# A change to a kernel

A Trainium2 kernel in raw Bass for eight cores. Each change is traced through the code before it is run; then its result is given, and at the end why.

## The inputs

From the reference program:

~~~python
kernel_name = 'mk_xattn_ffn_d1_seqx_r2_94c7ef'
~~~

The reference program's inputs, by name, type and shape, before any split over the cores:

~~~text
x: float32 [16, 224, 512]
ctx_1024: float32 [16, 750, 512]
mask_BxS2_ik0: int32 [16, 750]
L0_xattn_Wq: float32 [512, 512]
L0_xattn_bq: float32 [512]
L0_xattn_Wk: float32 [512, 512]
L0_xattn_bk: float32 [512]
L0_xattn_Wv: float32 [512, 512]
L0_xattn_bv: float32 [512]
L0_xattn_Wo: float32 [512, 512]
L0_xattn_bo: float32 [512]
L0_ffn_w_gate: float32 [2048, 512]
L0_ffn_w_up: float32 [2048, 512]
L0_ffn_w_down: float32 [512, 2048]
~~~

## The kernel

This version passes the check below. Parts that the changes do not touch are left out, as marked.

~~~python
from contextlib import ExitStack, contextmanager
import concourse.bass as bass
from concourse import mybir
ALU = mybir.AluOpType
ACT = mybir.ActivationFunctionType
AX = mybir.AxisListType
F32 = mybir.dt.float32
F32R = mybir.dt.float32r
BF16 = mybir.dt.bfloat16
I16 = mybir.dt.int16
I32 = mybir.dt.int32
CORES = 8
P = 128
BATCH, SQ, SK, H = 16, 224, 750, 512
B = BATCH // CORES
NH, HD = 16, 32
INNER = 2048
KC, IC = H // P, INNER // P
TOK = B * SQ
QT = SQ // 2
TILES = TOK // QT
WIN = 192
CH = WIN // 2
KEYS = B * WIN
STARTS = [SK - WIN, SK - 2 * WIN, SK - 3 * WIN, 0]
OVERLAP = 4 * WIN - SK
NWIN = len(STARTS)
PRODUCTS = ((0, 0), (0, 1), (1, 0))
QUADS = NH // 4
UNITS = B * QUADS
PARTS = 3
SCALE = HD ** -0.5
MASKED = -(2.0 ** 100)
MAGIC = 12582912.0
EPS = 1e-5
NBLK = INNER // 512
FREE = INNER * H // P
CHUNKS = 4
CF = FREE // CHUNKS
FFN_WEIGHTS = ("gate", "up", "down")
HALF = INNER // 2
def at_least(eng, sem, value):
    if value > 0:
        eng.wait_ge(sem, value)
def rows_of(j):
    return slice(j * HD, (j + 1) * HD)
@contextmanager
def cleared_semaphores(nc, tag):
    taken = []
    def sem(name):
        taken.append(nc.alloc_semaphore(name=tag + name))
        return taken[-1]
    yield sem
    nc.all_engine_barrier()
    nc.clear_and_free_semaphores(taken)
    nc.all_engine_barrier()
class Ternary:
    def __init__(self, nc, c, d, ctx):
        sem = lambda n: ctx.enter_context(nc.semaphore("t_" + n))
        self.nc, self.c, self.d = nc, c, d
        self.loaded = [[sem(f"loaded{m}_{k}") for k in range(CHUNKS)] for m in range(3)]
        self.summed, self.totalled, self.mean_chain = sem("summed"), sem("totalled"), sem("mean_chain")
        self.inverted, self.rounded = sem("inverted"), sem("rounded")
        self.scaled = [sem(f"scaled{k}") for k in range(CHUNKS)]
        self.done = [[sem(f"done{m}_{k}") for k in range(CHUNKS)] for m in range(3)]
    def raw(self, m, k):
        return self.c["raw"][m % 2][:, k * CF:(k + 1) * CF]
    def load(self, sp, m, k):
        if m == 2:
            sp.wait_ge(self.done[0][k], 1)
        sp.dma_start(self.raw(m, k), self.d[FFN_WEIGHTS[m]][:, k * CF:(k + 1) * CF]).then_inc(self.loaded[m][k], 16)
    def magnitude(self, act, m, k, junk):
        at_least(act, self.summed, CHUNKS * m + k)
        act.wait_ge(self.loaded[m][k], 16)
        self.nc.scalar.activation(junk, self.raw(m, k), ACT.Abs,
                                  accum_out=self.c["part"][:, m, k:k + 1]).then_inc(self.summed, 1)
    def total_of(self, m):
        return self.c["bank"][6][:, 480 + CHUNKS * m:480 + CHUNKS * (m + 1)]
    def total(self, pe, m):
        pe.wait_ge(self.summed, CHUNKS * (m + 1))
        self.nc.tensor.matmul(self.total_of(m), self.c["ones"][:], self.c["part"][:, m, :], start=True, stop=True,
                              skip_group_check=True).then_inc(self.totalled, 1)
    def mean(self, dve, m):
        c, nc = self.c, self.nc
        dve.wait_ge(self.totalled, m + 1)
        nc.vector.tensor_reduce(c["wsum"][:, m:m + 1], self.total_of(m), AX.X, ALU.add).then_inc(self.mean_chain, 1)
        dve.wait_ge(self.mean_chain, 2 * m + 1)
        nc.vector.tensor_scalar(c["wmean"][:, m:m + 1], c["wsum"][:, m:m + 1], 1.0 / (INNER * H), 1e-5,
                                ALU.mult, ALU.max).then_inc(self.mean_chain, 1)
        dve.wait_ge(self.mean_chain, 2 * m + 2)
        nc.vector.reciprocal(c["winv"][:, m:m + 1], c["wmean"][:, m:m + 1]).then_inc(self.inverted, 1)
    def integers(self, act, m, k):
        act.wait_ge(self.inverted, m + 1)
        self.nc.scalar.activation(self.chunk(m, k).bitcast(I16), self.raw(m, k), ACT.Copy,
                                  scale=self.c["winv"][:, m:m + 1]).then_inc(self.scaled[k], 1)
    def signs(self, dve, m, k):
        dve.wait_ge(self.scaled[k], 1)
        t = self.chunk(m, k)
        self.nc.vector.tensor_scalar(t, t.bitcast(I16), -1.0, 1.0, ALU.max, ALU.min).then_inc(self.done[m][k], 1)
    def ternary(self, dve, m, k):
        t, nth = self.chunk(m, k), CHUNKS * m + k + 1
        dve.wait_ge(self.inverted, m + 1)
        self.nc.vector.tensor_scalar(t.bitcast(I16), self.raw(m, k), self.c["winv"][:, m:m + 1], 1.0,
                                     ALU.mult, ALU.min).then_inc(self.rounded, 1)
        dve.wait_ge(self.rounded, nth)
        self.nc.vector.tensor_scalar(t, t.bitcast(I16), -1.0, None, ALU.max).then_inc(self.done[m][k], 1)
    def ready(self, pe, m):
        for k in range(CHUNKS):
            pe.wait_ge(self.done[m][k], 1)
    def chunk(self, m, k):
        return self.flat(m)[:, k * CF:(k + 1) * CF]
    def flat(self, m):
        return self.c[FFN_WEIGHTS[m]].rearrange("p a n -> p (a n)")
class Ffn:
    CA, CB = 7, 8
    def __init__(self, nc, c, d, tern, ctx, tile):
        sem = lambda n: ctx.enter_context(nc.semaphore("m_" + n))
        self.nc, self.c, self.d, self.tern, self.att = nc, c, d, tern, None
        room = c["raw"][1][0:QT]
        take = lambda at, n: room[:, at:at + n]
        self.h = take(0, INNER)
        self.sl = [take(INNER + i * 512, 512) for i in range(2)]
        self.hq = [take(INNER + 1024 + i * INNER // 2, INNER // 2).bitcast(BF16) for i in range(2)]
        self.y = [take(2 * INNER + 1024 + i * H, H) for i in range(2)]
        at = 2 * INNER + 1024 + 2 * H
        self.hi = take(at + IC * QT // 2, INNER // 2).bitcast(I16)
        self.hqT = c["raw"][1][:, at:at + IC * QT // 2].bitcast(BF16).rearrange("p (k t) -> p k t", t=QT)
        spare = c["late_x"]
        self.xn = spare[0:QT, 0:H]
# ... lines 130 to 138 left out
        self.hmax, self.hclip, self.hs = tile("hmax", [QT, NBLK + 1], F32), tile("hclip", [QT, 1], F32), tile("hs", [QT, 2], F32)
        bank = c["bank"]
        self.pT, self.pX, self.pG, self.pU, self.pD = bank[6], bank[7], bank[0:2], bank[2:4], bank[5]
        self.pH, self.pH0, self.pH1 = (bank[i].bitcast(BF16).rearrange("p (k t) -> p k t", t=P) for i in (4, 6, 7))
        self.turned_x = self.pT.bitcast(BF16)[:, 0:KC * QT].rearrange("p (c t) -> p c t", c=KC)
        self.a_ready = sem("a_ready")
# ... lines 145 to 154 left out
    def store(self, sp):
        for t in range(TILES - 1):
            sp.wait_ge(self.y_ready, t + 1)
            sp.dma_start(self.d["out"][t * QT:(t + 1) * QT, :], self.y[t % 2]).then_inc(self.y_stored[t % 2], 16)
        self.store_last(sp, 0)
    def all_stored(self, sp):
        sp.wait_ge(self.y_stored[0], 16 * TILES // 2)
        sp.wait_ge(self.y_stored[1], 16 * (TILES // 2 + 1))
    def store_last(self, eng, g):
        eng.wait_ge(self.y_ready, TILES + g)
        at = slice(g * H // 2, (g + 1) * H // 2)
        eng.dma_start(self.d["out"][(TILES - 1) * QT:TILES * QT, at], self.y[(TILES - 1) % 2][:, at]).then_inc(self.y_stored[1], 16)
    def biased(self, pool, t):
        pool.wait_ge(self.c["bo_loaded"], 16)
        pool.wait_ge(self.c["normed"], TILES)
        self.nc.gpsimd.tensor_tensor(self.x1[t], self.x1[t], self.c["bo"][0:QT, :], ALU.add).then_inc(self.x_biased, 1)
    def power(self, pool, t):
        pool.wait_ge(self.veps_ready, t + 1)
        pool.wait_ge(self.x_biased, TILES)
        self.nc.gpsimd.tensor_tensor(self.rstd[:], self.veps[:], self.c["half"][0:QT, 0:1], ALU.pow).then_inc(self.rstd_ready, 1)
    def project(self, pe, t):
        pe.wait_ge(self.c["wo_loaded"], 16)
        if self.att:
            pe.wait_ge(self.att["o_taken"], QUADS if t < 2 else UNITS)
        at_least(pe, self.x1_ready, t)
        for k in range(KC):
            ins = self.nc.tensor.matmul(self.pX[0:QT, :], self.c["oT"][:, k, t * QT:(t + 1) * QT], self.c["wo"][:, k, :],
                                        start=(k == 0), stop=(k == KC - 1))
        ins.then_inc(self.a_ready, 1)
    def turn_x(self, pe, t):
        pe.wait_ge(self.xq_ready, t + 1)
        at_least(pe, self.xq_placed, t)
        pe.wait_ge(self.tern.mean_chain, 5)
        for k in range(KC):
            ins = self.nc.tensor.transpose(self.turned_x[:, k, :], self.xq[t % 2][:, k * P:(k + 1) * P], self.c["ident_bf"][0:QT, 0:QT])
        ins.then_inc(self.xq_turned, 1)
    def gate_up(self, pe, t, n):
        if n == 0:
            pe.wait_ge(self.xq_placed, t + 1)
        if t == 0 and n == 0:
            self.tern.ready(pe, 1)
            if self.att:
                pe.wait_ge(self.att["p_ready"], 2 * UNITS)
        at_least(pe, self.h_ready, NBLK * t + n - 1)
        for pout, w in ((self.pG, self.c["gate"]), (self.pU, self.c["up"])):
            for k in range(KC):
                ins = self.nc.tensor.matmul(pout[n % 2][0:QT, :], self.xqT[t % 2][:, k, :], w[:, k, n * 512:(n + 1) * 512],
                                       start=(k == 0), stop=(k == KC - 1))
        ins.then_inc(self.gu_ready, 1)
    def hidden_bank(self, t, g):
        return (self.pH, self.pH0)[g if t == TILES - 1 else 0]
    def turn_h(self, pe, t, g):
        pe.wait_ge(self.hq_ready, 2 * t + g + 1)
        if g == 0 or t == TILES - 1:
# ... lines 209 to 212 left out
            if self.att:
                pe.wait_ge(self.att["o_taken"], UNITS)
        else:
            pe.wait_ge(self.h_placed, 2 * t + 1)
        for k in range(8):
            at = (8 * g + k) * P
            out = self.pH1 if (t, g) == (TILES - 1, 0) and k >= 4 else self.hidden_bank(t, g)
            ins = self.nc.tensor.transpose(out[:, k, 0:QT], self.hq[t % 2][:, at:at + P], self.c["ident_bf"][0:QT, 0:QT])
        ins.then_inc(self.h_turned, 1)
    def down(self, pe, t):
        if t == 0:
            self.tern.ready(pe, 2)
        pe.wait_ge(self.h_placed, 2 * t + 2)
        at_least(pe, self.y_ready, t)
        for k in range(IC):
            ins = self.nc.tensor.matmul(self.pD[0:QT, :], self.hqT[:, k, :], self.c["down"][:, k, :], start=(k == 0), stop=(k == IC - 1))
        ins.then_inc(self.d_ready, 1)
    def down_last(self, pe):
# ... lines 231 to 233 left out
        for part in range(2):
            pe.wait_ge(self.h_placed, 2 * t + part + 1)
            pe.wait_ge(self.h_rest_placed, 1)
            for g, out in enumerate((self.pD, self.pG[0])):
                for k in range(part * IC // 2, (part + 1) * IC // 2):
                    ins = self.nc.tensor.matmul(out[0:QT, 0:H // 2], self.hqT[:, k, :], self.c["down"][:, k, g * H // 2:(g + 1) * H // 2],
                                                start=(k == 0), stop=(k == IC - 1))
                if part == 1:
                    ins.then_inc(self.d_ready, 1)
    def place_x(self, act, t):
        act.wait_ge(self.xq_turned, t + 1)
        at_least(act, self.gu_ready, NBLK * (t - 1))
        self.nc.scalar.activation(self.xqT[t % 2], self.turned_x, ACT.Copy).then_inc(self.xq_placed, 1)
    def silu(self, act, t, n):
        act.wait_ge(self.gu_ready, NBLK * t + n + 1)
        at_least(act, self.h_ready, NBLK * t + n - 1)
        self.nc.scalar.activation(self.sl[n % 2], self.pG[n % 2][0:QT, :], ACT.Silu, scale=self.gu[t][:, 0:1]).then_inc(self.sl_ready, 1)
    def place_h(self, act, t, g):
        act.wait_ge(self.h_turned, 2 * t + g + 1)
        if g == 0:
            at_least(act, self.d_ready, t)
        self.nc.scalar.activation(self.hqT[:, 8 * g:8 * g + 8, :], self.hidden_bank(t, g)[:, :, 0:QT], ACT.Copy).then_inc(self.h_placed, 1)
    def place_first(self, act):
        act.wait_ge(self.h_turned, 2 * TILES - 1)
        act.wait_ge(self.d_ready, TILES - 1)
        self.nc.scalar.activation(self.hqT[:, 0:4, :], self.pH[:, 0:4, 0:QT], ACT.Copy).then_inc(self.h_placed, 1)
    def place_second(self, dve):
        dve.wait_ge(self.h_turned, 2 * TILES - 1)
        dve.wait_ge(self.d_ready, TILES - 1)
        self.nc.vector.tensor_copy(self.hqT[:, 4:8, :], self.pH1[:, 4:8, 0:QT]).then_inc(self.h_rest_placed, 1)
    def scale_h(self, act, t, g):
        act.wait_ge(self.chain_b, self.CB * t + self.CB)
        self.nc.scalar.activation(self.hi[:, g * HALF:(g + 1) * HALF], self.h[:, g * HALF:(g + 1) * HALF], ACT.Copy,
                                  scale=self.hs[:, 1:2]).then_inc(self.h_scaled[g], 1)
    def residual(self, dve, t):
        dve.wait_ge(self.a_ready, t + 1)
        dve.wait_ge(self.x_biased, t + 1)
        self.nc.vector.tensor_tensor(self.x1[t], self.pX[0:QT, :], self.x1[t], ALU.add).then_inc(self.x1_ready, 1)
    def moments(self, dve, t):
        dve.wait_ge(self.x1_ready, t + 1)
        self.nc.vector.bn_stats(self.stats[:], self.x1[t])
        self.nc.vector.drain()
        self.nc.vector.bn_aggr(self.mv[:], self.stats[:]).then_inc(self.chain_a, 1)
        dve.wait_ge(self.chain_a, self.CA * t + 1)
        self.nc.vector.tensor_scalar(self.veps[:], self.mv[:, 1:2], EPS, None, ALU.add).then_inc(self.veps_ready, 1)
    def scaled(self, dve, t):
        dve.wait_ge(self.rstd_ready, t + 1)
        self.nc.vector.tensor_scalar(self.xn, self.x1[t], self.mv[:, 0:1], self.rstd[:], ALU.subtract, ALU.mult).then_inc(self.chain_a, 1)
        dve.wait_ge(self.chain_a, self.CA * t + 2)
        self.nc.vector.tensor_reduce(self.amax[:], self.xn, AX.X, ALU.max, apply_absolute_value=True).then_inc(self.chain_a, 1)
# ... lines 284 to 297 left out
    def gated(self, dve, t, n):
        if n in (0, 2):
            at_least(dve, self.hq_ready, 2 * t - 1 + n // 2 if t else 0)
        dve.wait_ge(self.sl_ready, NBLK * t + n + 1)
        self.nc.vector.tensor_tensor(self.h[:, n * 512:(n + 1) * 512], self.sl[n % 2], self.pU[n % 2][0:QT, :], ALU.mult).then_inc(self.h_ready, 1)
    def largest(self, dve, t, n):
        dve.wait_ge(self.h_ready, NBLK * t + n + 1)
        self.nc.vector.tensor_reduce(self.hmax[:, n:n + 1], self.h[:, n * 512:(n + 1) * 512], AX.X, ALU.max,
                                apply_absolute_value=True).then_inc(self.chain_b, 1)
# ... lines 307 to 318 left out
    def quantised_h(self, dve, t, g):
        dve.wait_ge(self.h_scaled[g], t + 1)
        at_least(dve, self.h_turned, 2 * (t - 2) + g + 1)
        at = slice(g * HALF, (g + 1) * HALF)
        self.nc.vector.tensor_scalar(self.hq[t % 2][:, at], self.hi[:, at], 127.0, None, ALU.min).then_inc(self.hq_ready, 1)
    def result(self, dve, t):
        dve.wait_ge(self.d_ready, t + 1)
        dve.wait_ge(self.dq_ready, t + 1)
        at_least(dve, self.y_stored[t % 2], 16 * (t // 2))
        self.nc.vector.scalar_tensor_tensor(out=self.y[t % 2], in0=self.pD[0:QT, :], scalar=self.dq[t][:], in1=self.x1[t],
                                       op0=ALU.mult, op1=ALU.add).then_inc(self.y_ready, 1)
    def result_last(self, dve, g):
        t = TILES - 1
        dve.wait_ge(self.d_ready, TILES + g)
        dve.wait_ge(self.dq_ready, TILES)
        dve.wait_ge(self.y_stored[1], 16 * (TILES // 2 - 1))
        at = slice(g * H // 2, (g + 1) * H // 2)
        out = (self.pD, self.pG[0])[g]
        self.nc.vector.scalar_tensor_tensor(out=self.y[t % 2][:, at], in0=out[0:QT, 0:H // 2], scalar=self.dq[t][:], in1=self.x1[t][:, at],
                                            op0=ALU.mult, op1=ALU.add).then_inc(self.y_ready, 1)
    def pool_early(self, pool, n):
        if n == 0:
            for t in range(TILES):
                self.biased(pool, t)
        if n == 4:
            self.power(pool, 0)
        if n == 5:
            self.power(pool, 1)
    def scale_last(self, dve):
        dve.wait_ge(self.chain_b, self.CB * TILES)
        self.nc.vector.tensor_scalar(self.hi[:, HALF:], self.h[:, HALF:], self.hs[:, 1:2], 127.0, ALU.mult, ALU.min).then_inc(self.h_scaled[1], 1)
    def pool_main(self, pool):
        self.power(pool, 2)
        self.power(pool, 3)
    def pe_early(self, pe, n):
        if n == 4:
            self.project(pe, 0)
        if n == 5:
            self.project(pe, 1)
            self.tern.total(pe, 2)
        if n == 6:
            self.turn_x(pe, 0)
# ... lines 361 to 382 left out
    def act_early(self, act, n):
        if n == 7:
            self.place_x(act, 0)
            self.nc.scalar.activation(self.unused[:], self.c["half"][0:QT, 0:1], ACT.Silu)
# ... lines 387 to 413 left out
    def dve_early(self, dve, n):
        if n == 4:
            self.residual(dve, 0)
            self.moments(dve, 0)
        if n == 5:
            self.scaled(dve, 0)
            self.quantised(dve, 0)
            self.tern.mean(dve, 2)
            self.residual(dve, 1)
        if n == 6:
            self.moments(dve, 1)
            self.scaled(dve, 1)
    def dve_main(self, dve):
        for t in range(TILES):
            self.gated(dve, t, 0)
            if t == 0:
                self.quantised(dve, 1)
            else:
                self.quantised_h(dve, t - 1, 1)
            self.gated(dve, t, 1)
            self.largest(dve, t, 0)
            self.largest(dve, t, 1)
            if t == 1:
                self.tern.signs(dve, 2, 3)
            if t in (1, 2):
                self.quantised(dve, t + 1)
            if t > 1:
                self.result(dve, t - 2)
            self.gated(dve, t, 2)
            self.largest(dve, t, 2)
            if t == 0:
                self.tern.signs(dve, 2, 0)
            if t < 2:
                self.residual(dve, t + 2)
                self.moments(dve, t + 2)
            self.gated(dve, t, 3)
            self.largest(dve, t, 3)
            self.hidden_scale(dve, t)
            if t < 2:
                self.scaled(dve, t + 2)
            if t == TILES - 1:
                self.scale_last(dve)
            self.quantised_h(dve, t, 0)
            if t == 0:
                self.tern.signs(dve, 2, 1)
                self.tern.signs(dve, 2, 2)
        self.quantised_h(dve, TILES - 1, 1)
        self.place_second(dve)
        self.result(dve, TILES - 2)
        for g in range(2):
            self.result_last(dve, g)
class Attention:
    def __init__(self, nc, c, d, ctx):
        sem = lambda n: ctx.enter_context(nc.semaphore("a_" + n))
        self.nc, self.c, self.d = nc, c, d
        bank = c["bank"]
        self.pK, self.pX, self.pQ, self.pV = bank[0:4], bank[4:8], bank[4:8], bank[4:8]
        self.pM = bank[7][0:CH, 508:508 + 2 * B]
        self.pS, self.pE = c["banks"][0:QT, 0:4, 0:2 * WIN], c["banks"][0:CH, 0:4, :]
        self.pN = bank[6].bitcast(BF16)[:, 0:B * SQ]
        self.pO = bank[4:6]
        self.x_loaded = [sem(f"x_loaded{b}") for b in range(B)]
        self.ctx_loaded = [sem(f"ctx_loaded{k}") for k in range(KC)]
        self.row_loaded, self.counted, self.flagged, self.constant = sem("row_loaded"), sem("counted"), sem("flagged"), sem("constant")
        self.wq_loaded, self.wv_loaded, self.mask_loaded = sem("wq_loaded"), sem("wv_loaded"), sem("mask_loaded")
        self.bias_loaded, self.bv_loaded = sem("bias_loaded"), sem("bv_loaded")
        self.stat_done, self.veps_ready, self.rstd_ready = sem("stat_done"), sem("veps_ready"), sem("rstd_ready")
        self.ident_bf_done, self.picked, self.turned, self.placed = sem("ident_bf_done"), sem("picked"), sem("turned"), sem("placed")
        self.q_ready, self.q_taken = sem("q_ready"), sem("q_taken")
        self.wq_high, self.wq_low, self.xT_low = sem("wq_high"), sem("wq_low"), sem("xT_low")
        self.wv_high, self.wv_low = sem("wv_high"), sem("wv_low")
        self.general = None
    def window(self, sem):
        self.mask_ready, self.col_ready, self.col_taken = sem("mask_ready"), sem("col_ready"), sem("col_taken")
        self.ctx_high, self.ctx_low = sem("ctx_high"), sem("ctx_low")
        self.k_ready, self.k_taken, self.v_ready, self.v_taken = sem("k_ready"), sem("k_taken"), sem("v_ready"), sem("v_taken")
        self.s_ready, self.max_done = sem("s_ready"), sem("max_done")
        self.parted, self.nm_turned, self.nm_placed = sem("parted"), sem("nm_turned"), sem("nm_placed")
        self.e_ready, self.p_ready, self.o_ready = sem("e_ready"), sem("p_ready"), sem("o_ready")
        self.inverted, self.o_taken = sem("inverted"), sem("o_taken")
    def first_loads(self, sp):
        c, d = self.c, self.d
        sp.dma_start(c["mask_row"], d["mask"].rearrange("b k -> (b k)").rearrange("(a n) -> a n", a=1)).then_inc(self.row_loaded, 16)
        self.load_keys(sp, 0)
        for b in range(B):
            self.load_x(sp, b)
        self.load_keys(sp, 1)
    def load_keys(self, sp, k):
        c, d = self.c, self.d
        sp.dma_start(c["kc"][:, k, :], d["kc"][k]).then_inc(self.ctx_loaded[k], 16)
    def load_x(self, sp, b):
        c, d = self.c, self.d
        at = slice(2 * b * H, 2 * (b + 1) * H)
        sp.dma_start(c["x"][:, at], d["x"][:, at]).then_inc(self.x_loaded[b], 16)
    def load_mask(self, sp, w, loaded):
        sp.wait_ge(self.constant, 7)
        for b in range(B):
            sp.dma_start(self.c["mask_i"][0:P:HD, b, :], self.d["mask"][b:b + 1, STARTS[w]:STARTS[w] + WIN].to_broadcast([P // HD, WIN])).then_inc(loaded, 16)
    def next_loads(self, sp):
        c, d = self.c, self.d
        self.load_keys(sp, 2)
        self.load_keys(sp, 3)
        sp.dma_start(c["wq"], d["wq"].rearrange("p (c n) -> p c n", c=KC)).then_inc(self.wq_loaded, 16)
        sp.dma_start(c["bias"][:], d["bias"]).then_inc(self.bias_loaded, 16)
        self.load_mask(sp, 0, self.mask_loaded)
        sp.dma_start(c["bv"][:], d["bv"].to_broadcast([CH, H])).then_inc(self.bv_loaded, 16)
        sp.dma_start(c["wv"], d["wv"].rearrange("p (c n) -> p c n", c=KC)).then_inc(self.wv_loaded, 16)
    def load_bo(self, sp):
        sp.dma_start(self.c["bo"][0:QT, :], self.d["bo"].to_broadcast([QT, H])).then_inc(self.c["bo_loaded"], 16)
    def late_loads(self, sp):
        c, d = self.c, self.d
        sp.dma_start(c["wo"][:], d["wo"].rearrange("p (c n) -> p c n", c=KC)).then_inc(c["wo_loaded"], 16)
    def pool_constants(self, pool):
# ... lines 527 to 534 left out
        nc.gpsimd.memset(c["mask_i"][:], 0).then_inc(self.constant, 1)
        nc.gpsimd.memset(c["mxs"][:], 0.0).then_inc(self.constant, 1)
    def pool_power(self, pool):
        pool.wait_ge(self.constant, 7)
        pool.wait_ge(self.veps_ready, 1)
        self.nc.gpsimd.tensor_tensor(self.c["rstd"][:], self.c["veps"][:], self.c["half"][0:QT, 0:TILES], ALU.pow).then_inc(self.rstd_ready, 1)
    def count(self, act):
        act.wait_ge(self.row_loaded, 16)
        self.nc.scalar.activation(self.c["scrap_row"], self.c["mask_row"].rearrange("a (b k) -> a b k", b=B)[:, :, 0:STARTS[0]], ACT.Abs,
                                  accum_out=self.c["early"][:]).then_inc(self.counted, 1)
    def flag(self, dve):
        dve.wait_ge(self.counted, 1)
        self.nc.vector.tensor_scalar(self.c["flag"][:], self.c["early"][:], 0.0, None, ALU.not_equal).then_inc(self.flagged, 1)
        dve.wait_ge(self.flagged, 1)
    def norm(self, dve):
# ... lines 550 to 559 left out
        dve.wait_ge(self.constant, 7)
        nc.vector.tensor_copy(c["ident_bf"][:], c["ident"][:]).then_inc(self.ident_bf_done, 1)
        nc.vector.tensor_reduce(c["pick4"][:], c["ident"][:].rearrange("p (j r) -> p r j", r=HD)[:, 0:PARTS * QUADS, :], AX.X, ALU.add
                                ).then_inc(self.picked, 1)
        dve.wait_ge(self.picked, 1)
        nc.vector.tensor_reduce(c["pick1"][:], c["pick4"][:].rearrange("p (t q) -> p q t", t=PARTS), AX.X, ALU.add).then_inc(self.picked, 1)
        dve.wait_ge(self.picked, 2)
        nc.vector.tensor_copy(c["pick"][:], c["pick1"][:].rearrange("p (q a) -> p q a", a=1).to_broadcast([P, QUADS, CH])).then_inc(self.picked, 1)
        dve.wait_ge(self.rstd_ready, 1)
        for j in range(TILES):
            nc.vector.tensor_scalar(c["xhat"][:, j * H:(j + 1) * H], c["x"][:, j * H:(j + 1) * H], c["mv"][:, j, 0:1], c["rstd"][:, j:j + 1],
                                    ALU.subtract, ALU.mult).then_inc(c["normed"], 1)
    def mask_rows(self, dve, loaded, w):
        nc, c = self.nc, self.c
        dve.wait_ge(loaded, 16 * B)
        nc.vector.tensor_scalar(c["mbias"][:], c["mask_i"][:].rearrange("p b (a k) -> p b a k", a=1).to_broadcast([P, B, 2, WIN]),
                                0.0, MASKED, ALU.is_equal, ALU.mult).then_inc(self.mask_ready, 1)
        if w == NWIN - 1:
            dve.wait_ge(self.mask_ready, 1)
            nc.vector.memset(c["mbias"][:, :, :, WIN - OVERLAP:WIN], MASKED).then_inc(self.mask_ready, 1)
    def mask_columns(self, dve):
        dve.wait_ge(self.col_ready, 1)
        self.nc.vector.tensor_copy(self.c["mcol"][:], self.pM).then_inc(self.col_taken, 1)
    def keys(self, dve, m):
        dve.wait_ge(self.k_ready, m + 1)
        dve.wait_ge(self.bias_loaded, 16)
        self.nc.vector.tensor_scalar(self.c["kT"][:, m, :], self.pK[m][:, 0:KEYS], self.c["bias"][:, KC + m:KC + m + 1], None,
                                     ALU.add).then_inc(self.k_taken, 1)
    def values(self, dve, j):
        dve.wait_ge(self.v_ready, j + 1)
        dve.wait_ge(self.bv_loaded, 16)
        self.nc.vector.tensor_tensor(self.c["v"][:, j, :], self.pV[j][0:CH, :], self.c["bv"][:], ALU.add).then_inc(self.v_taken, 1)
    def largest(self, dve, i, b, g, mx):
        dve.wait_ge(self.s_ready, i + 1)
        out = mx[:, b, :, 4 * g:4 * g + 4].rearrange("q a j -> q j a")
        self.nc.vector.tensor_reduce(out, self.pS.rearrange("q j (a k) -> q j a k", a=2), AX.X, ALU.max, negate=True).then_inc(self.max_done, 1)
    def parts(self, dve, b, done):
        nc, c = self.nc, self.c
        at_least(dve, self.max_done, done)
        of = c["mx"][:, b].rearrange("q a (g j) -> q a j g", j=4)
        rest = c["mx_rest"][:, b].rearrange("q a (g j) -> q a j g", j=4)
        to = [c["mxs"][:, b].rearrange("q a (j r) -> q a j r", r=HD)[:, :, :, t * QUADS:(t + 1) * QUADS] for t in range(PARTS)]
        nc.vector.tensor_copy(to[0], of).then_inc(self.parted, 1)
        dve.wait_ge(self.parted, 4 * b + 1)
        nc.vector.tensor_tensor(rest, of, to[0], ALU.subtract).then_inc(self.parted, 1)
        nc.vector.tensor_tensor(to[1], of, to[0], ALU.subtract).then_inc(self.parted, 1)
        dve.wait_ge(self.parted, 4 * b + 3)
        nc.vector.tensor_tensor(to[2], rest, to[1], ALU.subtract).then_inc(self.parted, 1)
    def place_maxima(self, dve):
        dve.wait_ge(self.nm_turned, B)
        self.nc.vector.tensor_copy(self.c["nmT"][:].rearrange("p b t -> p (b t)"), self.pN).then_inc(self.nm_placed, 1)
    def normalise(self, dve, n):
        nc, c = self.nc, self.c
        b, g = place(n)
        dve.wait_ge(self.o_ready, n + 1)
        nc.vector.reciprocal(c["rs"][:, n % 2, :], self.pO[n % 2][:, SQ:2 * SQ]).then_inc(self.inverted, 1)
        dve.wait_ge(self.inverted, n + 1)
        nc.vector.tensor_tensor(c["oT"][:, g, b * SQ:(b + 1) * SQ], self.pO[n % 2][:, 0:SQ], c["rs"][:, n % 2, :], ALU.mult).then_inc(self.o_taken, 1)
    def place_x(self, act, j):
        act.wait_ge(self.turned, j + 1)
        self.nc.scalar.activation(self.c["xT_parts"][0][:, :, j * QT:(j + 1) * QT], self.pX[j][:, 0:KC * QT].rearrange("p (c t) -> p c t", c=KC),
                                  ACT.Copy).then_inc(self.placed, 1)
    def wq_to_high(self, act):
        act.wait_ge(self.wq_loaded, 16)
        for half in range(2):
            of = slice(half * KC // 2, (half + 1) * KC // 2)
            self.nc.scalar.activation(self.c["wq_parts"][0][:, of], self.c["wq"][:, of], ACT.Copy).then_inc(self.wq_high, 1)
    def wq_to_low(self, dve, half):
        dve.wait_ge(self.wq_high, half + 1)
        of = slice(half * KC // 2, (half + 1) * KC // 2)
        self.nc.vector.tensor_tensor(self.c["wq_parts"][1][:, of], self.c["wq"][:, of], self.c["wq_parts"][0][:, of].bitcast(F32),
                                     ALU.subtract).then_inc(self.wq_low, 1)
    def wv_to_high(self, act):
        act.wait_ge(self.wv_loaded, 16)
        self.nc.scalar.activation(self.c["wv_parts"][0], self.c["wv"], ACT.Copy).then_inc(self.wv_high, 1)
    def wv_to_low(self, dve):
        dve.wait_ge(self.wv_high, 1)
        self.nc.vector.tensor_tensor(self.c["wv_parts"][1], self.c["wv"], self.c["wv_parts"][0].bitcast(F32), ALU.subtract).then_inc(self.wv_low, 1)
    def ctx_to_high(self, act):
        act.wait_ge(self.k_ready, KC)
        self.nc.scalar.activation(self.c["ctx_parts"][0], self.c["ctxT"], ACT.Copy).then_inc(self.ctx_high, 1)
    def ctx_to_low(self, dve):
        dve.wait_ge(self.ctx_high, 1)
        dve.wait_ge(self.k_ready, KC)
        self.nc.vector.tensor_tensor(self.c["ctx_parts"][1], self.c["ctxT"], self.c["ctx_parts"][0].bitcast(F32), ALU.subtract).then_inc(self.ctx_low, 1)
    def x_low(self, dve, j):
        dve.wait_ge(self.placed, j + 1)
        at = slice(j * QT, (j + 1) * QT)
        self.nc.vector.tensor_tensor(self.c["xT_parts"][1][:, :, at], self.pX[j][:, 0:KC * QT].rearrange("p (c t) -> p c t", c=KC),
                                     self.c["xT_parts"][0][:, :, at].bitcast(F32), ALU.subtract).then_inc(self.xT_low, 1)
    def queries(self, act, m):
        act.wait_ge(self.q_ready, m + 1)
        act.wait_ge(self.bias_loaded, 16)
        self.nc.scalar.activation(self.c["qT"][:, m, :], self.pQ[m][:, 0:TOK], ACT.Identity,
                                  bias=self.c["bias"][:, m:m + 1]).then_inc(self.q_taken, 1)
    def exponentials(self, act, n, half):
        b, g = place(n)
        act.wait_ge(self.e_ready, n + 1)
        act.wait_ge(self.col_taken, 1)
        at_least(act, self.o_ready, n - 1)
        self.nc.scalar.activation(self.c["p"][n % 2][:, half], self.pE[:, :, half * SQ:(half + 1) * SQ], ACT.Exp, scale=SCALE,
                                  bias=self.c["mcol"][:, B * b + half:B * b + half + 1]).then_inc(self.p_ready, 1)
    def turn(self, pe, j):
        pe.wait_ge(self.constant, 7)
        pe.wait_ge(self.c["normed"], j + 1)
        for k in range(KC):
            ins = self.nc.tensor.transpose(self.pX[j][:, k * QT:(k + 1) * QT], self.c["xhat"][:, j * H + k * P:j * H + (k + 1) * P],
                                           self.c["ident"][0:QT, 0:QT])
        ins.then_inc(self.turned, 1)
    def pe_queries(self, pe, m):
        if m == 0:
            pe.wait_ge(self.wq_high, 2)
            pe.wait_ge(self.xT_low, TILES)
        if m == 3 and not self.general:
            pe.wait_ge(self.col_taken, 1)
        for i, (a, b) in enumerate(PRODUCTS):
            for k in range(KC):
                if m == 0 and a == 1 and k % 2 == 0:
                    pe.wait_ge(self.wq_low, k // 2 + 1)
                ins = self.nc.tensor.matmul(self.pQ[m][:, 0:TOK], self.c["wq_parts"][a][:, k, m * P:(m + 1) * P], self.c["xT_parts"][b][:, k, :],
                                            start=(i == 0 and k == 0), stop=(i == 2 and k == KC - 1))
        ins.then_inc(self.q_ready, 1)
    def pe_keys(self, pe, k):
        pe.wait_ge(self.ctx_loaded[k], 16)
        for m in range(KC):
            ins = self.nc.tensor.matmul(self.pK[m][:, 0:KEYS], self.c["wk"][:, k, m * P:(m + 1) * P], self.c["ctxT"][:, k, :],
                                        start=(k == 0), stop=(k == KC - 1))
            if k == KC - 1:
                ins.then_inc(self.k_ready, 1)
    def pe_values(self, pe, j, ks):
        if ks[0] == 0:
            pe.wait_ge(self.wv_low, 1)
            pe.wait_ge(self.ctx_low, 1)
            if not self.general:
                pe.wait_ge(self.q_taken, j + 1)
            if j == 3:
                pe.wait_ge(self.col_taken, 1)
        for k in ks:
            for i, (a, b) in enumerate(PRODUCTS):
                ins = self.nc.tensor.matmul(self.pV[j][0:CH, :], self.c["ctx_parts"][a][:, k, j * CH:(j + 1) * CH], self.c["wv_parts"][b][:, k, :],
                                            start=(k == 0 and i == 0), stop=(k == KC - 1 and i == 2))
        if ks[-1] == KC - 1:
            ins.then_inc(self.v_ready, 1)
    def turn_mask(self, pe, written):
        pe.wait_ge(self.mask_ready, written)
        for j in range(2 * B):
            ins = self.nc.tensor.matmul(self.pM[:, j:j + 1], self.c["mbias"][0:1, j // 2, 0, (j % 2) * CH:(j % 2 + 1) * CH],
                                        self.c["ones_bf"][0:1, 0:1], start=True, stop=True, skip_group_check=True)
        ins.then_inc(self.col_ready, 1)
    def scores(self, pe, i, b, g):
        c = self.c
        pe.wait_ge(self.q_taken, g + 1)
        if i == 0:
            pe.wait_ge(self.k_taken, KC)
            pe.wait_ge(self.col_taken, 1)
        at_least(pe, self.max_done, i)
        for j in range(4):
            self.nc.tensor.matmul(self.pS[:, j, :], c["ones_bf"][j * HD:j * HD + 1, 0:QT],
                                  c["mbias"][j * HD:j * HD + 1, b].rearrange("p a k -> p (a k)"), start=True, stop=False, skip_group_check=True)
        for a in range(2):
            at = b * SQ + a * QT
            for j in range(4):
                ins = self.nc.tensor.matmul(self.pS[:, j, a * WIN:(a + 1) * WIN], c["qT"][rows_of(j), g, at:at + QT],
                                            c["kT"][rows_of(j), g, b * WIN:(b + 1) * WIN], start=False, stop=True, skip_group_check=True)
        ins.then_inc(self.s_ready, 1)
    def turn_maxima(self, pe, b):
        pe.wait_ge(self.parted, 4 * (b + 1))
        pe.wait_ge(self.ident_bf_done, 1)
        if b == 0:
            pe.wait_ge(self.v_taken, 2 * B)
        for a in range(2):
            at = b * SQ + a * QT
            ins = self.nc.tensor.transpose(self.pN[:, at:at + QT], self.c["mxs"][:, b, a, :], self.c["ident_bf"][0:QT, 0:QT])
        ins.then_inc(self.nm_turned, 1)
    def turned_scores(self, pe, n):
        c = self.c
        b, g = place(n)
        if n == 0:
            pe.wait_ge(self.nm_placed, 1)
            pe.wait_ge(self.picked, 3)
        at_least(pe, self.p_ready, 2 * n)
        for half in range(2):
            at = b * WIN + half * CH
            for j in range(4):
                self.nc.tensor.matmul(self.pE[:, j, half * SQ:(half + 1) * SQ], c["kT"][rows_of(j), g, at:at + CH],
                                      c["qT"][rows_of(j), g, b * SQ:(b + 1) * SQ], start=True, stop=False, skip_group_check=True)
            for j in range(4):
                ins = self.nc.tensor.matmul(self.pE[:, j, half * SQ:(half + 1) * SQ], c["pick"][rows_of(j), g, :],
                                            c["nmT"][rows_of(j), b, :], start=False, stop=True, skip_group_check=True)
        ins.then_inc(self.e_ready, 1)
    def weigh(self, pe, n):
        c = self.c
        b, g = place(n)
        pe.wait_ge(self.p_ready, 2 * n + 2)
        at_least(pe, self.o_taken, n - 1)
        if n == 0:
            pe.wait_ge(self.v_taken, 2 * B)
        out = self.pO[n % 2]
        for half in range(2):
            for j in range(4):
                at = (4 * g + j) * HD
                self.nc.tensor.matmul(out[rows_of(j), 0:SQ], c["v"][:, 2 * b + half, at:at + HD], c["p"][n % 2][:, half, j, :],
                                      start=(half == 0), stop=(half == 1), skip_group_check=True)
        for half in range(2):
            for j in range(4):
                ins = self.nc.tensor.matmul(out[rows_of(j), SQ:2 * SQ], c["ones"][0:CH, 0:HD], c["p"][n % 2][:, half, j, :],
                                            start=(half == 0), stop=(half == 1), skip_group_check=True)
        ins.then_inc(self.o_ready, 1)
def place(n):
    return n // QUADS, n % QUADS
def flag_phase(nc, p):
    with nc.Block() as block:
        @block.sync
        def _(sp):
            p.first_loads(sp)
        @block.gpsimd
        def _(pool):
            p.pool_constants(pool)
        @block.vector
        def _(dve):
            p.flag(dve)
        @block.scalar
        def _(act):
            p.count(act)
SCORES = ((0, 0), (1, 0), (0, 1), (1, 1), (0, 2), (1, 2), (0, 3), (1, 3))
def fast_phase(nc, c, p, ffn, tern, ctx):
    sem = lambda n: ctx.enter_context(nc.semaphore("f_" + n))
    p.window(sem)
    ffn.att = {"o_taken": p.o_taken, "p_ready": p.p_ready}
    with nc.Block() as block:
# ... lines 790 to 802 left out
        @block.gpsimd
        def _(pool):
            p.pool_power(pool)
            for n in range(UNITS):
                ffn.pool_early(pool, n)
            ffn.pool_main(pool)
        @block.scalar
        def _(act):
            for j in range(TILES):
                p.place_x(act, j)
            p.wq_to_high(act)
            p.ctx_to_high(act)
            p.queries(act, 0)
            p.wv_to_high(act)
            p.queries(act, 1)
            tern.magnitude(act, 0, 0, tern.chunk(0, 0))
            p.queries(act, 2)
            tern.magnitude(act, 0, 1, tern.chunk(0, 1))
            p.queries(act, 3)
            for k in (2, 3):
                tern.magnitude(act, 0, k, tern.chunk(0, k))
            for k in range(CHUNKS):
                tern.magnitude(act, 1, k, c["turning"][:, 0:CF // 2].bitcast(BF16))
            act.wait_ge(tern.summed, 2 * CHUNKS)
            for n in range(UNITS):
                for half in range(2):
                    p.exponentials(act, n, half)
                if n in (2, 3, 4, 5):
                    tern.magnitude(act, 2, n - 2, tern.chunk(2, n - 2))
                ffn.act_early(act, n)
            ffn.act_main(act)
        @block.vector
        def _(dve):
            p.norm(dve)
            for j in range(TILES):
                p.x_low(dve, j)
            for half in range(2):
                p.wq_to_low(dve, half)
            p.mask_rows(dve, p.mask_loaded, 0)
            for m in range(KC):
                p.keys(dve, m)
            p.mask_columns(dve)
            p.ctx_to_low(dve)
            p.wv_to_low(dve)
            for i, (b, g) in enumerate(SCORES):
                p.largest(dve, i, b, g, c["mx"])
                if i >= 3 and i % 2 == 1:
                    p.values(dve, i // 2 - 1)
                if i == 4:
                    tern.mean(dve, 0)
                if i in (4, 5):
                    tern.ternary(dve, 0, i - 4)
                if i == 6:
                    p.parts(dve, 0, 7)
            p.parts(dve, 1, 8)
            p.values(dve, 3)
            p.place_maxima(dve)
            for n in range(UNITS):
                if n == 0:
                    tern.ternary(dve, 0, 2)
                    tern.ternary(dve, 0, 3)
                    tern.mean(dve, 1)
                p.normalise(dve, n)
                if n < CHUNKS:
                    tern.ternary(dve, 1, n)
                ffn.dve_early(dve, n)
            ffn.dve_main(dve)
        @block.tensor
        def _(pe):
            p.pe_keys(pe, 0)
            p.pe_keys(pe, 1)
            p.pe_keys(pe, 2)
            for j in range(TILES):
                p.turn(pe, j)
            p.pe_keys(pe, 3)
            p.pe_queries(pe, 0)
            p.turn_mask(pe, 1)
            p.pe_queries(pe, 1)
            p.scores(pe, 0, *SCORES[0])
            p.pe_queries(pe, 2)
            p.scores(pe, 1, *SCORES[1])
            p.pe_queries(pe, 3)
            for i in range(2, UNITS):
                p.scores(pe, i, *SCORES[i])
                if i == 6:
                    pe.wait_ge(tern.mean_chain, 1)
                p.pe_values(pe, (i - 2) // 2, (0, 1) if i % 2 == 0 else (2, 3))
                if i == 4:
                    tern.total(pe, 0)
            p.pe_values(pe, 3, (0, 1, 2, 3))
            for b in range(B):
                p.turn_maxima(pe, b)
            for n in range(UNITS + 1):
                if n < UNITS:
                    p.turned_scores(pe, n)
                if n == 0:
                    tern.total(pe, 1)
                if n > 0:
                    p.weigh(pe, n - 1)
                    ffn.pe_early(pe, n - 1)
            ffn.pe_main(pe)
def general_start(nc, c, p):
    with nc.Block() as block:
        @block.sync
        def _(sp):
            p.next_loads(sp)
        @block.gpsimd
        def _(pool):
            p.pool_power(pool)
        @block.vector
        def _(dve):
            p.norm(dve)
            for j in range(TILES):
                p.x_low(dve, j)
            for half in range(2):
                p.wq_to_low(dve, half)
            p.wv_to_low(dve)
        @block.scalar
        def _(act):
            for j in range(TILES):
                p.place_x(act, j)
            p.wq_to_high(act)
            for m in range(KC):
                p.queries(act, m)
            p.wv_to_high(act)
        @block.tensor
        def _(pe):
            for j in range(TILES):
                p.turn(pe, j)
            for m in range(KC):
                p.pe_queries(pe, m)
def general_window(nc, c, p, w, weights):
    with cleared_semaphores(nc, f"g{weights}{w}_") as sem:
        p.window(sem)
        written = 2 if w == NWIN - 1 else 1
        loaded, kept, chain = sem("loaded"), sem("kept"), sem("chain")
        with nc.Block() as block:
            @block.sync
            def _(sp):
                sp.wait_ge(p.mask_loaded, 16 * B)
                p.load_mask(sp, w, loaded)
                for k in range(KC):
                    sp.wait_ge(p.ctx_loaded[k], 16)
                    sp.dma_start(c["ctxT"][:, k, :], p.d["ctx"][w, k * P:(k + 1) * P, :]).then_inc(p.general[k], 16)
            @block.vector
            def _(dve):
# ... lines 949 to 951 left out
                p.mask_columns(dve)
                if not weights:
                    for i, (b, g) in enumerate(SCORES):
                        p.largest(dve, i, b, g, c["mx_now"] if w else c["mx"])
                    if w:
                        dve.wait_ge(p.max_done, UNITS)
                        nc.vector.tensor_tensor(c["mx"][:].rearrange("q b a h -> q (b a h)"), c["mx"][:].rearrange("q b a h -> q (b a h)"),
                                                c["mx_now"][:].rearrange("q b a h -> q (b a h)"), ALU.min).then_inc(kept, 1)
                else:
                    p.ctx_to_low(dve)
                    for j in range(2 * B):
                        p.values(dve, j)
                    for b in range(B):
                        p.parts(dve, b, 0)
                    p.place_maxima(dve)
                    for n in range(UNITS):
                        dve.wait_ge(p.o_ready, n + 1)
                        kept_o = c["acc"][:, n, :]
                        if w == 0:
                            nc.vector.tensor_copy(kept_o, p.pO[n % 2][:, 0:2 * SQ]).then_inc(p.o_taken, 1)
                        else:
                            nc.vector.tensor_tensor(kept_o, kept_o, p.pO[n % 2][:, 0:2 * SQ], ALU.add).then_inc(p.o_taken, 1)
                        if w == NWIN - 1:
                            b, g = place(n)
                            dve.wait_ge(p.o_taken, n + 1)
                            nc.vector.reciprocal(c["rs"][:, n % 2, :], kept_o[:, SQ:2 * SQ]).then_inc(chain, 1)
                            dve.wait_ge(chain, n + 1)
                            dve.wait_ge(p.v_ready, 2 * B)
                            nc.vector.tensor_tensor(c["oT"][:, g, b * SQ:(b + 1) * SQ], kept_o[:, 0:SQ], c["rs"][:, n % 2, :], ALU.mult)
            @block.scalar
            def _(act):
                if weights:
                    p.ctx_to_high(act)
                    for n in range(UNITS):
                        for half in range(2):
                            p.exponentials(act, n, half)
            @block.tensor
            def _(pe):
                for k in range(KC):
                    pe.wait_ge(p.general[k], 16 * (w + 1 + NWIN * weights))
                    p.pe_keys(pe, k)
                p.turn_mask(pe, written)
                if not weights:
                    for i, (b, g) in enumerate(SCORES):
                        p.scores(pe, i, b, g)
                else:
                    for j in range(2 * B):
                        p.pe_values(pe, j, (0, 1, 2, 3))
                    for b in range(B):
                        p.turn_maxima(pe, b)
                    for n in range(UNITS):
                        p.turned_scores(pe, n)
                        p.weigh(pe, n)
def general_ffn(nc, c, p, f, tern):
    with nc.Block() as block:
        @block.sync
        def _(sp):
            p.load_bo(sp)
            p.late_loads(sp)
            for m in range(3):
                for k in range(CHUNKS):
                    tern.load(sp, m, k)
        @block.scalar
        def _(act):
            for m in range(3):
                for k in range(CHUNKS):
                    tern.magnitude(act, m, k, tern.chunk(m, k))
        @block.tensor
        def _(pe):
            for m in range(3):
                at_least(pe, tern.mean_chain, 2 * m)
                tern.total(pe, m)
        @block.vector
        def _(dve):
            for m in range(2):
                tern.mean(dve, m)
                for k in range(CHUNKS):
                    tern.ternary(dve, m, k)
    with nc.Block() as block:
        @block.sync
        def _(sp):
            f.store(sp)
        @block.gpsimd
        def _(pool):
            for n in range(UNITS):
                f.pool_early(pool, n)
            f.pool_main(pool)
        @block.tensor
        def _(pe):
            f.project(pe, 0)
            f.project(pe, 1)
            f.turn_x(pe, 0)
            f.pe_main(pe)
        @block.scalar
        def _(act):
            f.act_early(act, UNITS - 1)
            f.act_main(act)
        @block.vector
        def _(dve):
            for n in range(UNITS):
                f.dve_early(dve, n)
            f.dve_main(dve)
def build(nc, d):
    c = {}
    with ExitStack() as ctx:
        def keep(name, shape, dtype):
            c[name] = ctx.enter_context(nc.sbuf_tensor(name + "_kept", shape, dtype))
            return c[name]
        def under(name, columns):
            with nc.sbuf_tensor(name + "_kept", [P, columns], F32R) as part:
                c[name] = part[:]
        sem = lambda n: ctx.enter_context(nc.semaphore("c_" + n))
        keep("ident", [P, P], F32)
        keep("ident_bf", [P, P], BF16)
        keep("ones", [P, P], F32)
        keep("ones_bf", [P, QT], BF16)
# ... lines 1068 to 1085 left out
        keep("mx_rest", [QT, B, 2, NH], F32)
        keep("mxs", [QT, B, 2, P], BF16)
        keep("nmT", [P, B, SQ], BF16)
        keep("rs", [P, 2, SQ], F32)
        for name in ("wsum", "wmean", "winv"):
            keep(name, [P, 3], F32)
# ... lines 1092 to 1107 left out
        c["xT"] = c["turning"][:, TILES * H:].rearrange("p (c t) -> p c t", c=KC)
        c["p"] = [c["turning"][0:CH, i * 8 * SQ:(i + 1) * 8 * SQ].rearrange("k (a j t) -> k a j t", a=2, j=4) for i in range(2)]
        under("wv_low", KC * H)
        keep("wv_or_o", [P, KC * H], F32)
# ... lines 1112 to 1118 left out
        c["scrap_row"] = c["raw0"][0:1, 2048:2048 + B * STARTS[0]].rearrange("a (b k) -> a b k", b=B)
        c["acc"] = c["raw1"][:, 0:UNITS * 2 * SQ].rearrange("p (n t) -> p n t", n=UNITS)
        c["gate"] = keep("gate_bf", [P, KC, INNER], BF16)[:]
        under("v_high", KC * (H + KEYS))
# ... lines 1123 to 1129 left out
        c["banks"] = ctx.enter_context(nc.psum_tensor("banks", [P, 8, 512], F32))
        c["bank"] = [c["banks"][:, i, :] for i in range(8)]
        for name in ("wo_loaded", "bo_loaded", "normed"):
            c[name] = sem(name)
        def tile(name, shape, dtype):
            return ctx.enter_context(nc.sbuf_tensor("m_" + name, shape, dtype))
# ... lines 1136 to 1143 left out
        with nc.Else():
            ffn.att, att.general = None, window_loaded
            general_start(nc, c, att)
            for weights in range(2):
# ... lines 1148 to 1151 left out
_NAMES = {"x": "x", "ctx": "ctx_1024", "mask": "mask_BxS2_ik0", "wq": "L0_xattn_Wq", "bq": "L0_xattn_bq", "wk": "L0_xattn_Wk",
          "bk": "L0_xattn_bk", "wv": "L0_xattn_Wv", "bv": "L0_xattn_bv", "wo": "L0_xattn_Wo", "bo": "L0_xattn_bo",
          "gate": "L0_ffn_w_gate", "up": "L0_ffn_w_up", "down": "L0_ffn_w_down"}
def kernel(**inputs):
# ... lines 1156 to 1159 left out
    def by_rows(w):
        return np.ascontiguousarray(w.reshape(-1, P, w.shape[1]).transpose(1, 0, 2).reshape(P, -1))
# ... lines 1162 to 1166 left out
    for core in range(CORES):
# ... lines 1168 to 1175 left out
    d = {n[3:]: nc.dram_tensor(n, v.shape, mybir.dt.from_np(v.dtype), kind="ExternalInput").ap() for n, v in maps[0].items()}
    d["out"] = nc.dram_tensor("out_0", (TOK, H), F32, kind="ExternalOutput").ap()
    build(nc, d)
    r = run_bass_kernel_spmd(nc, maps, core_ids=list(range(CORES)))
    return np.concatenate([r.results[core]["out_0"].reshape(B, SQ, H) for core in range(CORES)], axis=0)
~~~

## The check

Each version is built for the chip and then run in the instruction-level simulator with its race detector on. The run must end, and the outputs must be finite and agree with the reference within bounds. A version can fail by a data race, a semaphore race, a deadlock, NaN or inf, wrong values, a read of memory that it has not written, or a refusal by the build. The simulator fills memory that was never written with NaN and refuses most reads of bytes that still belong to an earlier tile.

## Change 1, to the kernel above

~~~diff
--- before.py
+++ after.py
@@ -470,7 +470,7 @@
         self.pK, self.pX, self.pQ, self.pV = bank[0:4], bank[4:8], bank[4:8], bank[4:8]
         self.pM = bank[7][0:CH, 508:508 + 2 * B]
         self.pS, self.pE = c["banks"][0:QT, 0:4, 0:2 * WIN], c["banks"][0:CH, 0:4, :]
-        self.pN = bank[6].bitcast(BF16)[:, 0:B * SQ]
+        self.pN = c["banks"][:, 0:2 * B, 448:448 + QT // 2].bitcast(BF16)
         self.pO = bank[4:6]
         self.x_loaded = [sem(f"x_loaded{b}") for b in range(B)]
         self.ctx_loaded = [sem(f"ctx_loaded{k}") for k in range(KC)]
@@ -607,7 +607,7 @@
         nc.vector.tensor_tensor(to[2], rest, to[1], ALU.subtract).then_inc(self.parted, 1)
     def place_maxima(self, dve):
         dve.wait_ge(self.nm_turned, B)
-        self.nc.vector.tensor_copy(self.c["nmT"][:].rearrange("p b t -> p (b t)"), self.pN).then_inc(self.nm_placed, 1)
+        self.nc.vector.tensor_copy(self.c["nmT"][:].rearrange("p b (a t) -> p (b a) t", a=2), self.pN).then_inc(self.nm_placed, 1)
     def normalise(self, dve, n):
         nc, c = self.nc, self.c
         b, g = place(n)
@@ -725,11 +725,11 @@
     def turn_maxima(self, pe, b):
         pe.wait_ge(self.parted, 4 * (b + 1))
         pe.wait_ge(self.ident_bf_done, 1)
-        if b == 0:
-            pe.wait_ge(self.v_taken, 2 * B)
+        pe.wait_ge(self.k_taken, KC)
+        if not self.general:
+            pe.wait_ge(self.max_done, UNITS)
         for a in range(2):
-            at = b * SQ + a * QT
-            ins = self.nc.tensor.transpose(self.pN[:, at:at + QT], self.c["mxs"][:, b, a, :], self.c["ident_bf"][0:QT, 0:QT])
+            ins = self.nc.tensor.transpose(self.pN[:, 2 * b + a, :], self.c["mxs"][:, b, a, :], self.c["ident_bf"][0:QT, 0:QT])
         ins.then_inc(self.nm_turned, 1)
     def turned_scores(self, pe, n):
         c = self.c
@@ -846,7 +846,7 @@
             p.wv_to_low(dve)
             for i, (b, g) in enumerate(SCORES):
                 p.largest(dve, i, b, g, c["mx"])
-                if i >= 3 and i % 2 == 1:
+                if i in (3, 5):
                     p.values(dve, i // 2 - 1)
                 if i == 4:
                     tern.mean(dve, 0)
@@ -855,11 +855,12 @@
                 if i == 6:
                     p.parts(dve, 0, 7)
             p.parts(dve, 1, 8)
-            p.values(dve, 3)
             p.place_maxima(dve)
+            p.values(dve, 2)
             for n in range(UNITS):
                 if n == 0:
                     tern.ternary(dve, 0, 2)
+                    p.values(dve, 3)
                     tern.ternary(dve, 0, 3)
                     tern.mean(dve, 1)
                 p.normalise(dve, n)
@@ -889,13 +890,15 @@
                 p.pe_values(pe, (i - 2) // 2, (0, 1) if i % 2 == 0 else (2, 3))
                 if i == 4:
                     tern.total(pe, 0)
-            p.pe_values(pe, 3, (0, 1, 2, 3))
+            p.pe_values(pe, 3, (0,))
             for b in range(B):
                 p.turn_maxima(pe, b)
+            p.pe_values(pe, 3, (1,))
             for n in range(UNITS + 1):
                 if n < UNITS:
                     p.turned_scores(pe, n)
                 if n == 0:
+                    p.pe_values(pe, 3, (2, 3))
                     tern.total(pe, 1)
                 if n > 0:
                     p.weigh(pe, n - 1)
~~~

### Trace

1. Hunks in order.
 - `__init__`: `pN` moves from `bank[6]` to `c["banks"][:, 0:2 * B, 448:448 + QT // 2].bitcast(BF16)`, that is banks 0–3, fp32 columns 448..503, shape [128, 4, 112] in bf16.
 - `place_maxima`: the `nmT` output is viewed as [128, 4, 112].
 - `turn_maxima`: the `v_taken >= 2 * B` wait goes. `k_taken >= KC` comes in and, outside the general path, `max_done >= UNITS`. Index is now `2 * b + a`.
 - DVE in `fast_phase`: `values(2)` leaves i == 7 and follows `place_maxima`. `values(3)` moves between `ternary(0,2)` and `ternary(0,3)`.
 - PE in `fast_phase`: `pe_values(3)` splits into (0,), (1,) and (2,3), around `turn_maxima` and after `turned_scores(0)`, in front of `tern.total(pe, 1)`.

2. Shapes of `pN`. B = 2, so 2*B = 4 banks; QT = 112, so 56 fp32 words hold 112 bf16 values. Each transpose takes `mxs[:, b, a, :]` [112, 128] to `pN[:, 2*b+a, :]` [128, 112], within one bank. The Trainium skill says a 2-byte PE transpose writes pairs as whole words; start byte 1792 is 4-byte aligned and the run of 112 is even, so each element lands in place. `nmT` with b stride 224 and a stride 112 gives the same 2*b+a order. Legal and consistent.

3. Do columns 448..503 of banks 0–3 collide with anything? `pK` uses columns 0:384, `pS` 0:384 (2*WIN), `pE` halves 0:224 and 224:448. For these three the bytes are disjoint, but the bank matters too: the transpose clears accumulation bits across the bank. `scores` groups are all stopped before `turn_maxima` in PE order, and the first `pE` groups start later. The open `pV[3]` group is in bank 7. No group is broken.

4. Engine conflicts in banks 0–3. `largest` on DVE reads them eight times, and `turn_maxima` waits `max_done >= 8`; `keys` readers are covered by `k_taken >= 4`. `place_maxima` reads after `nm_turned >= 2`, and `turned_scores(0)` waits `nm_placed >= 1`. In `general_window` with weights there is no `largest`, and `k_taken` covers the keys. Closed by these waits.

5. Does the split of `pe_values(3)` keep its group? k = 0 carries `start` at i == 0, and k = 3, i == 2 carries `stop`. Waits fire only for ks[0] == 0: `wv_low`, `ctx_low`, `q_taken >= 4`, `col_taken`. `v_ready` reaches 4 after (2,3). Accumulation in bank 7 is uninterrupted: `total(1)` comes after and writes bank 6.

6. Is there a cycle? DVE: `parts(1)`, `place_maxima` (needs `nm_turned` 2), `values(2)` (needs `v_ready` 3, reached at i = 7 on PE), `ternary(0,2)`, `values(3)` (needs `v_ready` 4). PE: `turn_maxima` needs `parted` 4 and 8 and `max_done` 8, all before `place_maxima`; `turned_scores(0)` needs `nm_placed`; `pe_values(3,(2,3))`; `total(1)` needs only `summed`. `weigh(0)` needs `v_taken` 4, and `values(3)` precedes `normalise(0)`. No cycle among the printed lines.

7. Now the removed wait. `turn_maxima(0)` used to hold the PE until `v_taken >= 4`, so every `pV` bank had been read before any later PE write. Who depended on it? `weigh(0)` writes bank 4 but has its own line `pe.wait_ge(self.v_taken, 2 * B)`. That one closes.

8. Another later writer is `tern.total(pe, 1)`. Its output is `c["bank"][6][:, 480 + CHUNKS * m:480 + CHUNKS * (m + 1)]`; with m = 1 that is bank 6, columns 484:488, all 128 partitions. `self.pV` is `bank[4:8]`, so `pV[2]` is bank 6 too. `values(2)` reads `self.pV[j][0:CH, :]`: partitions 0..95, columns 0..511, which contain 484:488. Same bytes.

9. What orders `values(2)` before `total(1)`? The only wait in `total` is `pe.wait_ge(self.summed, CHUNKS * (m + 1))`, i.e. `summed >= 8`. The printed increments of `summed` are ACT's `magnitude` calls, which wait on `loaded` and on earlier `summed`; the ACT items ahead (`place_x`, `wq_to_high`, `ctx_to_high`, `queries`, `wv_to_high`) wait for `turned` and for Q, K, weight and bias semaphores, none for `v_taken`. The SP lines of `fast_phase` that issue the loads are left out, so a delay hidden there cannot be excluded.

10. Could earlier PE waits imply it? Between `v_ready` = 3 and `total(1)`, PE waits are `max_done` 8, `parted`, `nm_placed` 1, `picked` 3. The newest DVE event among them is `place_maxima`, and `values(2)` stands directly after it on DVE. So `nm_placed` says nothing about `values(2)`. `pe_values(3,(2,3))` adds no wait. The `v_taken >= 4` check comes only in `weigh(0)`, after `total(1)`. In the old order values 2 and 3 both had to finish before `turn_maxima`, so this pair was ordered.

11. Does slow PE work save it? `turned_scores(0)` issues 16 matmuls and `pe_values(3,(2,3))` another 6 in between, so on a typical schedule `values(2)` would finish first. That is elapsed time, not order: no semaphore makes PE wait for `values(2)` before `total(1)`. The skill notes that PE and VectorE on one bank and quadrant at once is a collision, and asks for semaphore guarding by bank.

12. Remaining places. `total(0)` against V(2): PE waits `mean_chain >= 1` at i == 6 before writing bank 6; intact. `values(0)` and `values(1)` at i = 3 and 5 precede everything in question. `values(3)` reads bank 7; `project` writes bank 7 at n == 4, after `o_taken` and the `v_taken` check in `weigh(0)`. Fine. `total(1)` to `mean(1)` is ordered by `totalled`.

13. Weighing: layout, accumulation and progress hold. The single fault is that dropping the `v_taken` wait leaves the PE write by `total(1)` into bank 6, columns 484:488, unordered with the DVE read of `pV[2]` by the moved `values(2)`. Values would probably come out right in the typical schedule, but a detector that follows semaphores should report the pair. The forecast is a data race, with the unseen load lines the main reservation.

Verdict before the run: it fails with a data race (chance of passing: 14 in 100).

### Result

The version failed with a data race.

~~~text
PsumBankConflict: PSUM bank conflict (core 0): PE WRITE(banks) and the earlier DVE READ(banks) both use PSUM bank 6, partitions 0-31, and nothing orders them: the earlier instruction is DVE instruction #59 and engine PE is only synchronized with DVE instructions through #58.
Prior Instruction I-517 : DVE TensorTensor wait:S[a_bv_loaded]>=16 out=[dt.float32@v_kept_set+1024:[[2048, 96], [1, 512]]] in=[dt.float32@banks_set+3072:[[4096, 96], [1, 512]], dt.float32@bv_kept_set:[[512, 96], [1, 512]]] op=AluOpType.add  update:S[f_v_taken]++1
Current Instruction I-1164 :  PE Matmult wait:S[t_summed]>=8 out=[dt.float32@banks_set+3556:[[4096, 128], [1, 4]]] in=[dt.float32@part_kept_set+4:[[12, 128], [1, 4]], dt.float32@ones_kept_set:[[128, 128], [1, 128]]] start_tensor_calc=True stop_tensor_calc=True tile_size=(128, 128) tile_position=(0, 0)  update:S[t_totalled]++1
~~~

## Trying a fix

Steps 8 to 10 found this fault. PE I-1164 is `tern.total(pe, 1)`, writing bank 6 from column 484; DVE #59 (I-517) is `values(2)`, the third `v_taken` increment. PE is synchronized only through #58, `place_maxima`. The patch makes PE await count 3.

~~~diff
--- before.py
+++ after.py
@@ -900,4 +900,5 @@
                 if n == 0:
                     p.pe_values(pe, 3, (2, 3))
+                    pe.wait_ge(p.v_taken, 3)
                     tern.total(pe, 1)
                 if n > 0:
~~~

Count 3 includes `values(2)`, so its bank 6 read precedes `total(1)`. That read needs `v_ready` 3, already issued by PE, and the bias load, so no cycle arises. The fourth increment follows the three counted ones on DVE. Bank 7 and `weigh(0)` keep their wait for 4. The main risk is a left-out buffer alias: `exponentials(0)` no longer follows all of `pe_values(3)`. A pass is likely. Chance of passing: 84 in 100.

The patched version passed the check.

The pass confirms that the added wait closes the reported pair; the patched version was not run on a chip. It cures the fault and keeps the change's layout and split. PE gives up overlapping `total(1)` and what follows with an unfinished `values(2)`. Putting `values(2)` ahead of `place_maxima` would also order it, at the cost of that move. The forecast's buffer alias rested on left-out lines, and the check reported none.

## Why change 1 failed

The deciding rule is in the code and the message: a wait orders only what comes before the increments that it counts, and an event one instruction later on the same engine is outside it. Before the change, the removed wait held PE until all four `values` were done.

A chip can be harmed: the Trainium skill's PSUM page says that accesses by two engines to one bank and quadrant at once collide, and a write ahead of the read would spoil four columns of V.

The trace in hindsight. The forecast before the run was right, and by the reported cause. Steps 8 to 10 decided it: same bank and columns, `summed` as the only wait in `total`, and `nm_placed` too early on DVE to cover `values(2)`.

Step 10 is false where it lists "PE waits are `max_done` 8, `parted`, `nm_placed` 1, `picked` 3": `wv_low`, `ctx_low`, `q_taken` 4, `col_taken`, `ident_bf_done` and `k_taken` stand there too. None of them is raised by `values(2)` or by anything after it on DVE, so the conclusion holds.

The message settles step 9's reservation about unseen load lines: they do not order this pair. Step 4's `general_window` claim rests on left-out lines for `keys`. The pass of the patched version bears out, in the simulator, the layout and progress of steps 2 to 6 on the paths that the check ran.

To carry over. When a change removes a semaphore wait or moves a reader of a PSUM bank later, list every later access by another engine to that bank, reads and small side results included, and find for each the wait, direct or through a chain of engines, whose increment is on the read or on a later compute instruction or drain of its engine.
